# A change to a kernel

A Trainium2 kernel in raw Bass. Each change is traced through the code before it is run; then its result is given, and at the end why.

## The inputs

The reference program's inputs, by name, type and shape:

~~~text
x: float32 [32, 64, 128]
ctx_768: float32 [32, 64, 96]
L0_attn_key_param_tokens: float32 [512, 128]
L0_attn_value_param_tokens: float32 [512, 128]
L0_xattn_Wq: float32 [128, 1024]
L0_xattn_Wk: float32 [96, 1024]
L0_xattn_Wv: float32 [96, 1024]
L0_xattn_Wo: float32 [1024, 128]
L0_xattn_bo: float32 [128]
L0_ffn_W1: float32 [8, 128, 512]
L0_ffn_b1: float32 [8, 512]
L0_ffn_W2: float32 [8, 512, 128]
L0_ffn_b2: float32 [8, 128]
L0_ffn_Wr: float32 [128, 8]
L0_ffn_br: float32 [8]
~~~

## The kernel

This version passes the check below. Parts that the changes do not touch are left out, as marked.

~~~python
import math
from contextlib import ExitStack
import concourse.bass as bass
from concourse import mybir
ALU = mybir.AluOpType
ACT = mybir.ActivationFunctionType
F32 = mybir.dt.float32
F32R = mybir.dt.float32r
BF16 = mybir.dt.bfloat16
I32 = mybir.dt.int32
U32 = mybir.dt.uint32
AX = mybir.AxisListType
P = 128
EPS = 1e-5
def build_program(nc, x, ctx, key, value, wq, wk, wv, wo, bo, w1, b1, w2, b2, wr, br, out):
    B, L, D = x.shape
    C = ctx.shape[2]
    S = key.shape[0]
    INNER = wq.shape[1]
    DH = 64
    H = INNER // DH
    HP = H // 2
    E, _, F = w1.shape
    T = B * L
    NT = T // P
    SC = S // P
    FC = F // P
    NB = T // 512
    CB = T // 256
    assert D == P and L == DH and H * DH == INNER and T % 512 == 0
    U = 6
    TILES = NT + E - 1
    ROUNDS = -(-TILES // U)
    LAST = TILES - U * (ROUNDS - 1)
    REGION = T + P
    SPARE = TILES - NT
    PADS = 3
    ROW = D + 4
    GATE, TOKEN = D, D + 1
    EW = F + FC + D
    SCALE = 1.0 / 8.0
# ... lines 42 to 44 left out
    routed = nc.dram_tensor("routed_rows", [E * REGION + SPARE * P, ROW], F32).ap()
    es = ExitStack()
    with es:
        def sb(name, shape, dt=F32):
            return es.enter_context(nc.sbuf_tensor(name, shape, dt))
        def pb(name, shape):
            return es.enter_context(nc.psum_tensor(name, shape, F32))
        def sem(name):
            return es.enter_context(nc.semaphore(name))
# ... lines 54 to 119 left out
        r2 = sb("r2", [P, D])
# ... lines 121 to 154 left out
        def part(*shape):
            size = math.prod(shape)
            at, taken[0] = taken[0], taken[0] + size
            assert taken[0] <= 2 * H * 256
            flat = kf[:, at:at + size]
            if len(shape) == 1:
                return flat
            if len(shape) == 2:
                return flat.rearrange("p (a n) -> p a n", n=shape[1])
            return flat.rearrange("p (a c n) -> p a c n", c=shape[1], n=shape[2])
# ... lines 165 to 186 left out
        def o2_of(p):
            return o2_lasts[p - NT] if isinstance(p, int) and p >= NT - 2 else o2_bank
# ... lines 189 to 212 left out
        pt_ready, pt_ok, o2_ps = sem("pt_ready"), sem("pt_ok"), sem("o2_ps")
        r2_ok, st2_ok, mv2_ok, ve2_ok, rs2_ok, x2_ok = (sem("r2_ok"), sem("st2_ok"), sem("mv2_ok"), sem("ve2_ok"),
                                                          sem("rs2_ok"), sem("x2_ok"))
        x2t_ps, x2t_ok, lg_ps, lg_ok, lmax_ok, lidx_ok, lidf_ok, oh_ok, ld_ok, lsum_ok = (
            sem("x2t_ps"), sem("x2t_ok"), sem("lg_ps"), sem("lg_ok"), sem("lmax_ok"), sem("lidx_ok"),
            sem("lidf_ok"), sem("oh_ok"), sem("ld_ok"), sem("lsum_ok"))
        rank_ps, place_ok, seen_up, placed_ok, placed2, row_ok, pos_ok = (
            sem("rank_ps"), sem("place_ok"), sem("seen_up"), sem("placed_ok"), sem("placed2"), sem("row_ok"), sem("pos_ok"))
        scat_ok = [sem("scat_ok0"), sem("scat_ok1")]
        count_ps, tab, table_ok = sem("count_ps"), sem("tab"), sem("table_ok")
# ... lines 223 to 230 left out
        CONSTS = 12
        def wait(eng, s, n):
            if not isinstance(n, int) or n > 0:
                eng.wait_ge(s, n)
        def waits_apart(eng, *waits):
            counts = [n if isinstance(n, int) else eng.to_reg(n) for _, n in waits]
            eng.wait_ge(const_ok, 1)
            for (s, _), n in zip(waits, counts):
                wait(eng, s, n)
        def tiles(eng, slot):
            for u in range(U):
                slot(0, u)
            with eng.Fori(1, ROUNDS - 1) as i:
                for u in range(U):
                    slot(i, u)
            for u in range(LAST):
                slot(ROUNDS - 1, u)
        KEYS, VALUES = "keys", "values"
# ... lines 249 to 251 left out
        OPEN = len(opening)
# ... lines 253 to 255 left out
        def shared(g):
            return g[1] == VALUES and g[2] % 2 == 0
        SHARED = sum(map(shared, opening))
        def kz_of(at):
            return ring[(at if at == 0 else at + 2) % 5]
        HALVES = (ring[1], ring[2])
        GROUP_BEFORE = (-5, -2, -1, 0, None, None, 1, 2)
        HALF_BEFORE = (-4, -3)
        def places(s, last):
            if not last or s == 0:
                return list(enumerate((even, odd)[s % 2]))
            return list(enumerate((1, VALUES, g) for g in (4, 6, 5, 7))) if s == 1 else []
        GROUPS = 16 * CB
        def z_copy(copy, bank, q, g, b, h2, *how):
            pair, four = g[2] // 4, g[2] % 4
            src = bank[L * b:L * (b + 1), 256 * h2:256 * (h2 + 1)].rearrange("p (c d) -> p c d", d=D)
            return copy(z_all[L * h2:L * (h2 + 1), q, pair, b, 2 * four:2 * four + 2, :], src, *how)
        def ahead(i, u, n):
            if isinstance(i, int) and U * i + u + n >= TILES:
                return None
            return i + (u + n) // U, (u + n) % U
        def back(i, u, n):
            return (i, u - n) if u >= n else (i - 1, u - n + U)
# ... lines 279 to 305 left out
            def ctx_load(n, slot):
                sp.wait_ge(ctxt_ps, n - 1)
                sp.dma_start(ctx_in[:, slot, :, :],
                             cf[bass.ds(n * 256, 256), :].rearrange("(c p) d -> p c d", p=P)
                             ).then_inc(ctx_in_ok[slot], 16)
# ... lines 311 to 322 left out
            def tile_load(i, u):
                wait(sp, token_ok, U * i + u - U + 1)
                at = sp.value_load(row_of[0:1, bass.ds(U * i + u, 1)], min_val=0,
                                   max_val=E * REGION + (SPARE - 1) * P)
                sp.dma_start(xs[:, u, :], routed[bass.ds(at, P), :]).then_inc(xs_ok[u], 16)
# ... lines 328 to 364 left out
            def norm_inverses(n):
                pl.wait_ge(ssv_ok, n + 1)
                wait(pl, r1_ok, n)
                g.tensor_tensor(inv[:, :], ssv[:, :], minus_half[:, :], ALU.pow).then_inc(inv_ok, 1)
            def scales1(n):
                pl.wait_ge(mv1_ok, n + 1)
                g.tensor_tensor(ve1[:, :], mv1[:, :, 1], eps[:, :], ALU.add).then_inc(ve1_ok, 1)
                pl.wait_ge(ve1_ok, n + 1)
                wait(pl, x1_ok, n)
                g.tensor_tensor(rs1[:, :], ve1[:, :], minus_half[:, :], ALU.pow).then_inc(rs1_ok, 1)
            def add_bias(n):
                pl.wait_ge(x1_ok, n + 1)
                g.tensor_tensor(x1b_all[:, 4 * n:4 * n + 4, :], x1[:, n % 2, :, :],
                                bo_all[:, :].unsqueeze(1).broadcast_to([P, 4, D]), ALU.add).then_inc(x1b_ok, 1)
# ... lines 379 to 384 left out
            def x1t_copy(p, s):
                wait(pl, s_ready, p - 1)
                src = x1t_all[:, P * p:P * (p + 1)] if isinstance(p, int) else x1t_all[:, bass.ds(p * P, P)]
                g.tensor_copy(x1t[:, s % 2, :], src).then_inc(x1t_ok, 1)
            def rstd(p):
                pl.wait_ge(mv2_ok, p + 1)
                g.tensor_tensor(ve2[:, :], mv2[:, 1:2], eps[:, 0:1], ALU.add).then_inc(ve2_ok, 1)
                pl.wait_ge(ve2_ok, p + 1)
                g.tensor_tensor(rs2[:, :], ve2[:, :], minus_half[:, 0:1], ALU.pow).then_inc(rs2_ok, 1)
            def scatter(p, s):
                if isinstance(p, int) and p == NT - 2:
                    pl.wait_ge(pad_ok, 16 * E)
                waits_apart(pl, (row_ok, p + 1), (pos_ok, p + 1))
                g.indirect_dma_start(out=routed,
                                     out_offset=bass.IndirectOffsetOnAxis(ap=posi[:, s % 2:s % 2 + 1].bitcast(U32), axis=0),
                                     in_=row[:, s % 2, :], in_offset=None, bounds_check=last_routed,
                                     oob_is_err=False).then_inc(scat_ok[s % 2], 16)
            def slot(p, s, last=False):
                if not (isinstance(p, int) and p == 0):
                    scatter(p - 1, s - 1)
                x1t_copy(p + 2, s)
                rstd(p)
# ... lines 407 to 421 left out
            def scatter_out(i, u):
                waits_apart(pl, (o3_ok, U * i + u + 1))
                g.indirect_dma_start(out=of,
                                     out_offset=bass.IndirectOffsetOnAxis(ap=token[:, u, :].bitcast(U32), axis=0),
                                     in_=ot[:, u, :], in_offset=None, bounds_check=last_token,
                                     oob_is_err=False).then_inc(out_ok[u], 16)
            def slot(i, u):
                if not (isinstance(i, int) and U * i + u < 2):
                    scatter_out(*back(i, u, 2))
                pl.wait_ge(ve3_ok, U * i + u + 1)
                g.tensor_tensor(rs3[:, u % 3, :], ve3[:, u % 3, :], minus_half[:, 0:1], ALU.pow).then_inc(rs3_ok, 1)
# ... lines 433 to 436 left out
        def _(pe):
# ... lines 438 to 443 left out
            def x_transposes(n):
                pe.wait_ge(x_in_ok[n], 16)
                wait(pe, x_lo_ok, n)
                for c in range(4):
                    t = nc.tensor.transpose(bank[1][:, P * c:P * (c + 1)], x_in[:, n, c, :], ident[:, :])
                t.then_inc(xt_ps, 1)
# ... lines 450 to 465 left out
            def square_sums(n):
                pe.wait_ge(sqsum_ok, 3 * (n + 1))
                wait(pe, ssv_ok, n)
                for t in range(4):
                    m = mm(bank[6][:, t:t + 1], ss_sb[:, n % 2, P * t:P * (t + 1)], ones[:, :], start=True, stop=True)
                m.then_inc(ss_ps, 1)
            def gather(n):
                pe.wait_ge(gelu_ok, SC * (n + 1))
                wait(pe, r1_ok, n - 1)
                if n == 0:
                    pe.wait_ge(value_in_ok, 16)
                for t in range(4):
                    for c in range(SC):
                        m = mm(bank[4 + n % 2][:, P * t:P * (t + 1)], g_sb[:, n % 2, c, P * t:P * (t + 1)],
                               value_in[:, c, :], start=(c == 0), stop=(c == SC - 1))
                m.then_inc(o1_ps, 1)
            def x1_transposes(n):
                pe.wait_ge(x1_ok, n + 1)
                wait(pe, x1t_all_ok, n)
                for c in range(4):
                    t = nc.tensor.transpose(bank[7][:, P * c:P * (c + 1)], x1[:, n % 2, c, :], ident[:, :])
                t.then_inc(x1t_ps, 1)
# ... lines 488 to 510 left out
                for c in range(4):
                    at = (4 * (i % 2) + c) * P
                    t = nc.tensor.transpose(bank[i % 4][:, P * c:P * c + rows], w[:, at:at + P], ident[0:rows, 0:rows])
                t.then_inc(wt_ps, 1)
            for i in range(4):
                weight_transposes(i)
            def products(what, i):
                half, h2 = i // 2, i % 2
                o = (a_bank, b_bank)[what][i]
                if what and i < 2:
                    pe.wait_ge(wt_ok, 5 + i)
                elif what and i == 2:
                    pe.wait_ge(ssv_ok, NB)
                elif what:
                    pe.wait_ge(a_lo_ok, 4)
                elif i < 2:
                    pe.wait_ge(gelu_ok, SC * NB)
                else:
                    pe.wait_ge(r1_ok, NB)
                for c in range(4):
                    hp = 4 * half + c
                    rows = slice(DH * h2, DH * (h2 + 1))
                    left = (wkt, wvt)[what][rows, hp, :]
                    right = (wqt, wo_in)[what][rows, hp, :]
                    m = mm(o[0:C, P * c:P * (c + 1)], left, right, start=True, stop=True)
                m.then_inc(ab_ps, 1)
            def ctx_transposes(n, slot, p=None):
                pe.wait_ge(ctx_in_ok[slot], 8 * (n - slot) + 16)
                wait(pe, ctxt_ok, n)
                if p is None:
                    pe.wait_ge(x1t_all_ok, NB - 1)
                else:
                    pe.wait_ge(r2_ok, p + 1)
                for c in range(2):
                    t = nc.tensor.transpose(bank[7][0:C, P * c:P * (c + 1)], ctx_in[:, slot, c, :], ident[:, :])
                t.then_inc(ctxt_ps, 1)
            def group(o, block, q, g):
                if g[1] == KEYS:
                    if g[2] == 0:
                        pe.wait_ge(ctxt_lo_ok, block + 1)
                    for c in range(2):
                        ah, al = a_hi[:, c, g[2], :], a_lo[:, c, g[2], :]
                        half = o[:, 256 * c:256 * (c + 1)]
                        mm(half, ah, ctxt_hi[:, q, :], start=True, stop=False)
                        mm(half, ah, ctxt_lo[:, q, :], start=False, stop=False)
                        m = mm(half, al, ctxt_hi[:, q, :], start=False, stop=True)
                else:
                    pair, four = g[2] // 4, g[2] % 4
                    hi, lo = ctxt_hi[:, q, P * pair:P * (pair + 1)], ctxt_lo[:, q, P * pair:P * (pair + 1)]
                    bh, bl = b_hi[:, :, 2 * four:2 * four + 2, :], b_lo[:, :, 2 * four:2 * four + 2, :]
                    o = o.rearrange("p (a c d) -> p a c d", a=2, c=2)
                    mm(o, hi, bh, start=True, stop=False)
                    mm(o, hi, bl, start=False, stop=False)
                    m = mm(o, lo, bh, start=False, stop=True)
                m.then_inc(kz_ps, 1)
            def group_left(p, s, was, last):
                before = opening[-8:] if isinstance(p, int) and p == 0 else [g for _, g in places(s + 1, False)]
                both = before + [g for _, g in places(s, last)]
                wait(pe, kz_ok, OPEN + 8 * p + was + 1)
                if shared(both[8 + was]):
                    wait(pe, z_ok, SHARED + 2 * p + sum(map(shared, both[:8 + was + 1])) - sum(map(shared, before)))
            def slot_group(p, s, at, g, last):
                if GROUP_BEFORE[at] is not None:
                    group_left(p, s, GROUP_BEFORE[at], last)
                group(kz_of(at), blk(p) + g[0], (s // 2 + g[0]) % 2, g)
            def opening_group(n):
                g, was = opening[n], n - 5
                if was >= 0:
                    wait(pe, kz_ok, was + 1)
                    if shared(opening[was]):
                        wait(pe, z_ok, sum(map(shared, opening[:was + 1])))
                elif n < 3:
                    pe.wait_ge(a_lo_ok, n + 1)
                else:
                    pe.wait_ge(b_lo_ok, 4)
                group(ring[n % 5], g[0], g[0], g)
            def cross_scores(p, s):
                q, j = s // 2 % 2, s % 2
                pe.wait_ge(x1t_ok, p + 1)
                wait(pe, sub_ok, p)
                pe.wait_ge(kz_ok, 8 if isinstance(p, int) and p == 0
                           else OPEN + 8 * (p - j - 2) + even.index((1, KEYS, 7)) + 1)
                for half in range(2):
                    for b in range(2):
                        at = P * j + L * b
                        m = mm(bank[half][L * b:L * (b + 1), :].rearrange("q (h k) -> q h k", k=L),
                               x1t[:, s % 2, L * b:L * (b + 1)], kp_all[:, q, 8 * half:8 * half + 8, at:at + L],
                               start=True, stop=True)
                m.then_inc(s_ready, 1)
            def prob_transposes(p, s, last, halves=(0, 1)):
                pe.wait_ge(pn_ok, p + 1)
                for half in halves:
                    if not (last and s >= 2):
                        group_left(p, s, HALF_BEFORE[half], last)
                    for c in range(HP // 2):
                        at = HP * half + 2 * c
                        t = nc.tensor.transpose(HALVES[half][:, P * c:P * (c + 1)],
                                                pn_sb[:, at:at + 2, :].rearrange("p a k -> p (a k)"), ident[:, :])
                    t.then_inc(pt_ready, 1)
            def attend(p, s):
                q, j = s // 2 % 2, s % 2
                o = o2_of(p)
                if not (isinstance(p, int) and p >= NT - 2):
                    wait(pe, place_ok, p)
                if isinstance(p, int) and p < 2:
                    pe.wait_ge(kz_ok, OPEN)
                else:
                    pe.wait_ge(kz_ok, GROUPS if isinstance(p, int) and p == NT - 1 else OPEN + 8 * (p - 1) - j)
                pe.wait_ge(z_ok, 2 * p + 2)
                if isinstance(p, int) and p == NT - 2:
                    group_left(NT - 3, 1, 1, last=True)
                for c in range(HP):
                    if c % (HP // 2) == 0:
                        pe.wait_ge(pt_ok, 2 * p + 2 * c // HP + 1)
                    for b in range(2):
                        m = mm(o[L * b:L * (b + 1), :], pt_sb[:, c, L * b:L * (b + 1)],
                               z_all[:, q, j, b, c, :], start=(c == 0), stop=(c == HP - 1))
                m.then_inc(o2_ps, 1)
            def x2_transpose(p, j, has_ctx):
                pe.wait_ge(x2_ok, p + 1)
                if isinstance(p, int) and p == NT - 2:
                    pe.wait_ge(pad_at_ok, 1)
                if has_ctx is not None:
                    pe.wait_ge(ctxt_ok, has_ctx + 1)
                nc.tensor.transpose(bank[7][:, 0:P], row[:, j, 0:D], ident[:, :]).then_inc(x2t_ps, 1)
            def router_logits(p):
                pe.wait_ge(x2t_ok, p + 1)
                mm(lg_bank, x2t[:, :], wr_sb[:, :], start=True, stop=True).then_inc(lg_ps, 1)
            def ranks(p):
                pe.wait_ge(oh_ok, p + 1)
                wait(pe, seen_up, p)
                o = rank_bank
                mm(o, before_b[:, :], oh_b[:, :], start=True, stop=False)
                mm(o, ones_b[:, :], seen_b[:, :], start=False, stop=True).then_inc(rank_ps, 1)
            def expert_counts(pairs):
                pe.wait_ge(seen_up, pairs)
                mm(rank_bank, ones_b[:, :], seen_b[:, :], start=True, stop=True).then_inc(count_ps, 1)
            def slot(p, s, last=False):
                j = s % 2
                def kz(*at):
                    for place, g in places(s, last):
                        if place in at and not (last and s == 1 and place >= 2):
                            slot_group(p, s, place, g, last)
                cross_scores(p + 1, s + 1)
                kz(0)
                if not (isinstance(p, int) and p == 0):
                    ranks(p - 1)
                prob_transposes(p, s, last)
                kz(1, 2)
                attend(p, s)
                kz(3)
                has_ctx = j == 0 and not last
                if has_ctx:
                    ctx_transposes(blk(p) + 2, (s // 2) % 2, p)
                kz(4, 5, 6)
                if last and s == 1:
                    cross_scores(NT - 1, 3)
                x2_transpose(p, j, blk(p) + 2 if has_ctx else None)
                kz(7)
                router_logits(p)
            def blk(p):
                return p // 2 if isinstance(p, int) else blk_of[0]
            blk_of = [None]
            x1_transposes(NB - 2)
            weight_transposes(4)
            weight_transposes(5)
            pe.wait_ge(wt_ok, 4)
            for i in range(4):
                products(0, i)
            ctx_transposes(0, 0)
            pe.wait_ge(wt_ok, 6)
            products(1, 0)
            products(1, 1)
            products(1, 2)
            ctx_transposes(1, 1)
            products(1, 3)
            pe.wait_ge(small_in_ok, 64)
            pe.wait_ge(b_lo_ok, 1)
            nc.tensor.transpose(bank[0][:, 0:E * FC], b1_in[:, :], ident[0:E * FC, 0:E * FC]).then_inc(b1t_ps, 1)
            pe.wait_ge(ctxt_ok, 2)
            x1_transposes(NB - 1)
            for n in range(9):
                opening_group(n)
            cross_scores(0, 0)
            for n in range(9, OPEN):
                opening_group(n)
            for s in range(4):
                slot(s, s)
            with pe.Fori(1, NT // 4 - 1) as i:
                for s in range(4):
                    blk_of[0] = 2 * i + s // 2
                    slot(4 * i + s, s)
            slot(NT - 4, 0, last=True)
            slot(NT - 3, 1, last=True)
            prob_transposes(NT - 2, 2, last=True)
            attend(NT - 2, 2)
            ranks(NT - 3)
            (at5, values5), (at7, values7) = places(1, True)[2:]
            slot_group(NT - 3, 1, at5, values5, last=True)
            expert_counts(NT - 2)
            slot_group(NT - 3, 1, at7, values7, last=True)
            prob_transposes(NT - 1, 3, last=True, halves=(0,))
            x2_transpose(NT - 2, 0, None)
            prob_transposes(NT - 1, 3, last=True, halves=(1,))
            router_logits(NT - 2)
            attend(NT - 1, 3)
            ranks(NT - 2)
            x2_transpose(NT - 1, 1, None)
            router_logits(NT - 1)
            ranks(NT - 1)
            expert_counts(NT)
            def transpose_rows(i, u):
                pe.wait_ge(xs_ok[u], 16 * (i + 1))
                nc.tensor.transpose(bank[u % 2][:, 0:P], xs[:, u, 0:D], ident[:, :]).then_inc(xst_ps, 1)
            def hidden(i, u):
                t = U * i + u
                pe.wait_ge(ew_ok, t + 1)
                pe.wait_ge(xst_ok, t + 1)
                for c in range(FC):
                    m = mm(bank[2 + u % 2][:, P * c:P * (c + 1)], ew[:, u, P * c:P * (c + 1)], xst[:, u % 2, :],
                           start=True, stop=True)
                m.then_inc(h_ps, 1)
            def project(i, u, e):
                t = U * i + u
                pe.wait_ge(h_ok, FC * (t + 1))
                wait(pe, yb_ok, t - 1)
                for c in range(FC):
                    m = mm(bank[4 + u % 2][:, 0:D], ht[:, u % 2, c, :], w2_all[:, bass.ds(e, 1), c, :],
                           start=(c == 0), stop=(c == FC - 1))
                m.then_inc(y_ps, 1)
            def slot(i, u):
                e = pe.value_load(expert_of[0:1, bass.ds(U * i + u, 1)], min_val=0, max_val=E - 1)
                if ahead(i, u, 2):
                    transpose_rows(*ahead(i, u, 2))
                if ahead(i, u, 1):
                    hidden(*ahead(i, u, 1))
                project(i, u, e)
            pe.wait_ge(table_ok, 1)
            pe.wait_ge(experts_in_ok, 48)
            transpose_rows(0, 0)
            transpose_rows(0, 1)
            hidden(0, 0)
            tiles(pe, slot)
        @block.scalar
        def _(act):
            a = nc.scalar.activation
            def split_x(n):
                act.wait_ge(xt_ps, n + 1)
                wait(act, sc_ps, SC * n)
                a(x_hi, bank[1], ACT.Copy).then_inc(x_hi_ok, 1)
            def gelu(n, c):
                i = SC * n + c
                act.wait_ge(sc_ps, i + 1)
                if c == 0:
                    wait(act, o1_ps, n - 1)
                a(g_sb[:, n % 2, c, :], sc_bank[i % 3], ACT.Gelu).then_inc(gelu_ok, 1)
            def square(n, c):
                act.wait_ge(gelu_ok, SC * n + c + 1)
                wait(act, sqsum_ok, 3 * n)
                a(sq_sb[:, c, :], g_sb[:, n % 2, c, :], ACT.Square).then_inc(sq_ok, 1)
            def x1t_copy(n):
                act.wait_ge(x1t_ps, n + 1)
                a(x1t_all[:, 512 * n:512 * (n + 1)], bank[7], ACT.Copy).then_inc(x1t_all_ok, 1)
            act.wait_ge(seen_ok, 5)
            a(table_in[:, :], eps[:, 0:1], ACT.Gelu)
            split_x(0)
            for n in range(NB):
                for c in range(SC):
                    gelu(n, c)
                    if 1 <= c < 3:
                        square(n, c - 1)
                if n + 1 < NB:
                    split_x(n + 1)
                square(n, 2)
                square(n, 3)
                if n >= 2:
                    x1t_copy(n - 2)
            for i in range(6):
                act.wait_ge(wt_ps, i + 1)
                dst, rows = ((wqt, P), (wkt, C), (wvt, C))[i // 2]
                a(dst[:, 4 * (i % 2):4 * (i % 2) + 4, :],
                  bank[i % 4].rearrange("p (c n) -> p c n", n=P)[:, :, 0:rows], ACT.Copy).then_inc(wt_ok, 1)
                if i == 3:
                    x1t_copy(NB - 2)
            def ab_copy(i):
                act.wait_ge(ab_ps, i + 1)
                half, h2 = i // 2 % 2, i % 2
                src = (a_bank + list(b_bank))[i][0:C, :].rearrange("c (a d) -> c a d", d=D)
                if i < 4:
                    a(a_hi[:, h2, 4 * half:4 * half + 4, :], src, ACT.Copy).then_inc(a_hi_ok, 1)
                else:
                    a(b_hi[:, h2, 4 * half:4 * half + 4, :], src, ACT.Copy).then_inc(b_ok, 1)
            def ctx_copy(n, slot):
                act.wait_ge(ctxt_ps, n + 1)
                a(ctxt[:, slot, :], bank[7][0:C, 0:256], ACT.Copy).then_inc(ctxt_ok, 1)
            for i in range(4):
                ab_copy(i)
            a(table_in[:, :], eps[:, 0:1], ACT.Exp)
            ctx_copy(0, 0)
            ab_copy(4)
            ab_copy(5)
            ctx_copy(1, 1)
            ab_copy(6)
            ab_copy(7)
            act.wait_ge(b1t_ps, 1)
            a(ew_all[:, :, F:F + FC], bank[0][:, 0:E * FC].rearrange("p (e c) -> p e c", c=FC), ACT.Copy
              ).then_inc(b1t_ok, 1)
            x1t_copy(NB - 1)
            def kz_copy(n, bank, q, g):
                act.wait_ge(kz_ps, n + 1)
                if g[1] == KEYS:
                    m = a(kp_all[:, q, 2 * g[2]:2 * g[2] + 2, :], bank.rearrange("p (c t) -> p c t", t=256),
                          ACT.Copy)
                else:
                    for b in ((1,) if shared(g) else (0, 1)):
                        for h2 in range(2):
                            m = z_copy(a, bank, q, g, b, h2, ACT.Copy)
                m.then_inc(kz_ok, 1)
            def exps(p):
                act.wait_ge(sub_ok, p + 1)
                wait(act, pn_ok, p)
                a(pe_sb[:, :, :], ps_sb[:, :, :], ACT.Exp, scale=SCALE).then_inc(exp_ok, 1)
            def gate_exp(p):
                act.wait_ge(ld_ok, p + 1)
                wait(act, row_ok, p)
                a(lexp[:, :], ld[:, :], ACT.Exp, accum_out=lsum[:, :]).then_inc(lsum_ok, 1)
            def prob_copy(p, halves=(0, 1)):
                for half in halves:
                    act.wait_ge(pt_ready, 2 * p + half + 1)
                    a(pt_sb[:, HP // 2 * half:HP // 2 * (half + 1), :],
                      HALVES[half].rearrange("p (c q) -> p c q", q=P), ACT.Copy).then_inc(pt_ok, 1)
            def x2t_copy(p):
                act.wait_ge(x2t_ps, p + 1)
                a(x2t[:, :], bank[7][:, 0:P], ACT.Copy).then_inc(x2t_ok, 1)
            def slot(p, s, n, last=False):
                def kz(*at):
                    for place, g in places(s, last):
                        if place in at and not (last and s == 1 and place >= 2):
                            kz_copy(OPEN + 8 * p + place, kz_of(place), (s // 2 + g[0]) % 2, g)
                if not (isinstance(p, int) and p == 0):
                    gate_exp(p - 1)
                kz(0)
                prob_copy(p)
                exps(p + 1)
                kz(1, 2, 3)
                if s % 2 == 0 and not last:
                    ctx_copy(n + 2, (s // 2) % 2)
                kz(4, 5)
                x2t_copy(p)
                kz(6, 7)
            for n, g in enumerate(opening):
                if n == 13:
                    exps(0)
                kz_copy(n, ring[n % 5], g[0], g)
            for s in range(4):
                slot(s, s, s // 2)
            with act.Fori(1, NT // 4 - 1) as i:
                for s in range(4):
                    slot(4 * i + s, s, 2 * i + s // 2)
            slot(NT - 4, 0, NT // 2 - 2, last=True)
            slot(NT - 3, 1, NT // 2 - 2, last=True)
            prob_copy(NT - 2)
            exps(NT - 1)
            gate_exp(NT - 3)
            for place, g in places(1, True)[2:]:
                kz_copy(OPEN + 8 * (NT - 3) + place, kz_of(place), (NT // 2 - 1) % 2, g)
            prob_copy(NT - 1, halves=(0,))
            x2t_copy(NT - 2)
            prob_copy(NT - 1, halves=(1,))
            gate_exp(NT - 2)
            x2t_copy(NT - 1)
            gate_exp(NT - 1)
            def transposed_copy(i, u):
                t = U * i + u
                act.wait_ge(xst_ps, t + 1)
                wait(act, h_ps, t - 1)
                a(xst[:, u % 2, :], bank[u % 2][:, 0:P], ACT.Copy).then_inc(xst_ok, 1)
            def gelus(i, u):
                t = U * i + u
                act.wait_ge(h_ps, t + 1)
                wait(act, y_ps, t - 1)
                for c in range(FC):
                    a(ht[:, u % 2, c, :], bank[2 + u % 2][:, P * c:P * (c + 1)], ACT.Gelu,
                      bias=ew[:, u, F + c:F + c + 1]).then_inc(h_ok, 1)
            def slot(i, u):
                if ahead(i, u, 2):
                    transposed_copy(*ahead(i, u, 2))
                if ahead(i, u, 1):
                    gelus(*ahead(i, u, 1))
            a(table_in[:, :], eps[:, 0:1], ACT.Gelu)
            transposed_copy(0, 0)
            transposed_copy(0, 1)
            gelus(0, 0)
            tiles(act, slot)
        @block.vector
        def _(dve):
            v = nc.vector
            dve.wait_ge(keyt_ps, 1)
            v.tensor_copy(key_hi, bank[0]).then_inc(key_hi_ok, 1)
            dve.wait_ge(key_hi_ok, 1)
            v.tensor_tensor(key_lo, bank[0], key_hi.bitcast(F32), ALU.subtract).then_inc(key_lo_ok, 1)
            def split_x(n):
                dve.wait_ge(x_hi_ok, n + 1)
                wait(dve, sc_ps, SC * n)
                v.tensor_tensor(x_lo, bank[1], x_hi.bitcast(F32), ALU.subtract).then_inc(x_lo_ok, 1)
            def mean_squares(n):
                dve.wait_ge(ss_ps, n + 1)
                wait(dve, inv_ok, n)
                v.tensor_scalar(ssv[:, :], bank[6][:, 0:4], 1.0 / S, None, ALU.mult).then_inc(ssv_ok, 1)
            def stats1(n):
                dve.wait_ge(inv_ok, n + 1)
                dve.wait_ge(o1_ps, n + 1)
                wait(dve, x1_ok, n)
                for t in range(4):
                    m = v.scalar_tensor_tensor(r1[:, t, :], bank[4 + n % 2][:, P * t:P * (t + 1)], inv[:, t:t + 1],
                                               x_in[:, n, t, :], ALU.mult, ALU.add)
                m.then_inc(r1_ok, 1)
                dve.wait_ge(r1_ok, n + 1)
                for t in range(4):
                    m = v.bn_stats(st1[:, t, :], r1[:, t, :])
                m.then_inc(st1_ok, 1)
                dve.wait_ge(st1_ok, n + 1)
                wait(dve, ve1_ok, n)
                for t in range(4):
                    m = v.bn_aggr(mv1[:, t, :], st1[:, t, :])
                m.then_inc(mv1_ok, 1)
            def norm1(n):
                dve.wait_ge(rs1_ok, n + 1)
                wait(dve, x1t_ps, n - 1)
                wait(dve, x1b_ok, n - 1)
                for t in range(4):
                    m = v.tensor_scalar(x1[:, n % 2, t, :], r1[:, t, :], mv1[:, t, 0:1], rs1[:, t:t + 1],
                                        ALU.subtract, ALU.mult)
                m.then_inc(x1_ok, 1)
            def add_squares(n, step):
                if step < 2:
                    dve.wait_ge(sq_ok, SC * n + 2 * step + 2)
                    v.tensor_tensor(sq2[:, step, :], sq_sb[:, 2 * step, :], sq_sb[:, 2 * step + 1, :], ALU.add
                                    ).then_inc(sqsum_ok, 1)
                else:
                    dve.wait_ge(sqsum_ok, 3 * n + 2)
                    wait(dve, ss_ps, n - 1)
                    v.tensor_tensor(ss_sb[:, n % 2, :], sq2[:, 0, :], sq2[:, 1, :], ALU.add).then_inc(sqsum_ok, 1)
            split_x(0)
            for n in range(NB):
                if n >= 2:
                    stats1(n - 2)
                add_squares(n, 0)
                if n >= 2:
                    norm1(n - 2)
                if n + 1 < NB:
                    split_x(n + 1)
                add_squares(n, 1)
                add_squares(n, 2)
                if n >= 1:
                    mean_squares(n - 1)
            stats1(NB - 2)
            mean_squares(NB - 1)
            norm1(NB - 2)
            stats1(NB - 1)
            def a_low(i):
                dve.wait_ge(a_hi_ok, i + 1)
                half, h2 = i // 2, i % 2
                v.tensor_tensor(a_lo[:, h2, 4 * half:4 * half + 4, :],
                                a_bank[i][0:C, :].rearrange("c (a d) -> c a d", d=D),
                                a_hi[:, h2, 4 * half:4 * half + 4, :].bitcast(F32), ALU.subtract).then_inc(a_lo_ok, 1)
            a_low(0)
            norm1(NB - 1)
            for i in range(1, 4):
                a_low(i)
            def split_ctx(n, slot):
                dve.wait_ge(ctxt_ok, n + 1)
                if not (isinstance(n, int) and n < 2):
                    dve.wait_ge(kz_ps, OPEN + 8 * (2 * n - 5) + 7)
                v.tensor_copy(ctxt_hi[:, slot, :], ctxt[:, slot, :]).then_inc(ctxt_hi_ok, 1)
                dve.wait_ge(ctxt_hi_ok, n + 1)
                v.tensor_tensor(ctxt_lo[:, slot, :], ctxt[:, slot, :], ctxt_hi[:, slot, :].bitcast(F32), ALU.subtract
                                ).then_inc(ctxt_lo_ok, 1)
            for i in range(4):
                if i % 2 == 0:
                    split_ctx(i // 2, i // 2)
                dve.wait_ge(b_ok, i + 1)
                half, h2 = i // 2, i % 2
                v.tensor_tensor(b_lo[:, h2, 4 * half:4 * half + 4, :],
                                b_bank[i][0:C, :].rearrange("c (a d) -> c a d", d=D),
                                b_hi[:, h2, 4 * half:4 * half + 4, :].bitcast(F32), ALU.subtract).then_inc(b_lo_ok, 1)
            def z_part(n, bank, q, g):
                dve.wait_ge(kz_ps, n + 1)
                z_copy(v.tensor_copy, bank, q, g, 0, 0)
                z_copy(v.tensor_copy, bank, q, g, 0, 1).then_inc(z_ok, 1)
            def heads(t):
                return t[:, :].unsqueeze(2).broadcast_to([P, H, L])
            def maxes(p):
                dve.wait_ge(s_ready, p + 1)
                v.reduce_max(smax[:, :], s_ps, AX.X).then_inc(max_ok, 1)
            def subtract_max(p):
                dve.wait_ge(max_ok, p + 1)
                wait(dve, exp_ok, p)
                v.tensor_tensor(ps_sb[:, :, :], s_ps, heads(smax), ALU.subtract).then_inc(sub_ok, 1)
            def sums(p):
                dve.wait_ge(exp_ok, p + 1)
                v.reduce_sum(psum_l[:, :], pe_sb[:, :, :], AX.X).then_inc(sum_ok, 1)
            def reciprocals(p):
                dve.wait_ge(sum_ok, p + 1)
                v.reciprocal(pinv[:, :], psum_l[:, :]).then_inc(pinv_ok, 1)
            def normalise(p):
                dve.wait_ge(pinv_ok, p + 1)
                wait(dve, pt_ready, 2 * p)
                v.tensor_tensor(pn_sb[:, :, :], pe_sb[:, :, :], heads(pinv), ALU.mult).then_inc(pn_ok, 1)
            def at(tensor, p):
                return tensor[:, p, :] if isinstance(p, int) else tensor[:, bass.ds(p, 1), :]
            def add_x1(p):
                dve.wait_ge(o2_ps, p + 1)
                v.tensor_tensor(r2[:, :], o2_of(p), at(x1b_all, p), ALU.add).then_inc(r2_ok, 1)
            def stats2(p):
                dve.wait_ge(r2_ok, p + 1)
                v.bn_stats(st2[:, :], r2[:, :]).then_inc(st2_ok, 1)
                waits_apart(dve, (x2_ok, p), (st2_ok, p + 1))
                v.bn_aggr(mv2[:, :], st2[:, :]).then_inc(mv2_ok, 1)
            def norm2(p, s):
                dve.wait_ge(rs2_ok, p + 1)
                if not (isinstance(p, int) and p < 2):
                    dve.wait_ge(scat_ok[s % 2], 8 * (p - s % 2))
                v.tensor_scalar(row[:, s % 2, 0:D], r2[:, :], mv2[:, 0:1], rs2[:, :], ALU.subtract, ALU.mult
                                ).then_inc(x2_ok, 1)
            def choose(p):
                dve.wait_ge(lg_ps, p + 1)
                v.tensor_tensor(lg[:, :], lg_bank, br_all[:, :], ALU.add).then_inc(lg_ok, 1)
                waits_apart(dve, (lg_ok, p + 1))
                v.max(lmax[:, :], lg[:, :]).then_inc(lmax_ok, 1)
                waits_apart(dve, (lmax_ok, p + 1))
                v.max_index(lidx[:, :], lmax[:, :], lg[:, :]).then_inc(lidx_ok, 1)
                v.tensor_scalar(ld[:, :], lg[:, :], lmax[:, 0:1], None, ALU.subtract).then_inc(ld_ok, 1)
                dve.wait_ge(lidx_ok, p + 1)
                v.tensor_copy(lidf[:, :], lidx[:, 0:1]).then_inc(lidf_ok, 1)
                dve.wait_ge(lidf_ok, p + 1)
                wait(dve, rank_ps, p)
                v.tensor_scalar(oh_b[:, :], expert_no[:, :], lidf[:, :], None, ALU.is_equal).then_inc(oh_ok, 1)
            def read_ranks(p):
                dve.wait_ge(rank_ps, p + 1)
                v.tensor_tensor(place[:, :], rank_bank, region_base[:, :], ALU.add).then_inc(place_ok, 1)
                v.tensor_tensor(seen_b[:, :], seen_b[:, :], oh_b[:, :], ALU.add).then_inc(seen_up, 1)
            def finish_row(p, s):
                dve.wait_ge(place_ok, p + 1)
                v.tensor_tensor(placed[:, :], place[:, :], oh_b[:, :], ALU.mult).then_inc(placed_ok, 1)
                dve.wait_ge(lsum_ok, p + 1)
                v.reciprocal(row[:, s % 2, GATE:GATE + 1], lsum[:, :])
                src = token_no[:, p:p + 1] if isinstance(p, int) else token_no[:, bass.ds(p, 1)]
                v.tensor_copy(row[:, s % 2, TOKEN:TOKEN + 1].bitcast(I32), src).then_inc(row_ok, 1)
                dve.wait_ge(placed_ok, p + 1)
                v.reduce_sum(posf[:, :], placed[:, :], AX.X).then_inc(placed2, 1)
                dve.wait_ge(placed2, p + 1)
                v.tensor_copy(posi[:, s % 2:s % 2 + 1], posf[:, :]).then_inc(pos_ok, 1)
            def slot(p, s, n, last=False):
                first = isinstance(p, int) and p == 0
                def z_at(which):
                    mine = [(at, g) for at, g in places(s, last) if shared(g)]
                    if mine:
                        at, g = mine[which]
                        z_part(OPEN + 8 * p + at, kz_of(at), (s // 2 + g[0]) % 2, g)
                maxes(p + 1)
                if not first:
                    read_ranks(p - 1)
                subtract_max(p + 1)
                z_at(0)
                if not first:
                    finish_row(p - 1, (s - 1) % 2)
                sums(p + 1)
                add_x1(p)
                reciprocals(p + 1)
                stats2(p)
                if s % 2 == 1:
                    z_at(1)
                norm2(p, s)
                normalise(p + 1)
                if s % 2 == 0:
                    z_at(1)
                if s % 2 == 0 and not last:
                    split_ctx(n + 2, (s // 2) % 2)
                if last and s == 1:
                    maxes(NT - 1)
                    subtract_max(NT - 1)
                choose(p)
            mine = [n for n, g in enumerate(opening) if shared(g)]
            def opening_part(i):
                z_part(mine[i], ring[mine[i] % 5], 0, opening[mine[i]])
            opening_part(0)
            maxes(0)
            subtract_max(0)
            opening_part(1)
            sums(0)
            opening_part(2)
            reciprocals(0)
            normalise(0)
            opening_part(3)
            for s in range(4):
                slot(s, s, s // 2)
            with dve.Fori(1, NT // 4 - 1) as i:
                for s in range(4):
                    slot(4 * i + s, s, 2 * i + s // 2)
            slot(NT - 4, 0, NT // 2 - 2, last=True)
            slot(NT - 3, 1, NT // 2 - 2, last=True)
            sums(NT - 1)
            add_x1(NT - 2)
            read_ranks(NT - 3)
            stats2(NT - 2)
            reciprocals(NT - 1)
            dve.wait_ge(count_ps, 1)
            v.tensor_tensor(pad_at[:, :], rank_bank[0:1, :], region_base[0:1, :], ALU.add).then_inc(pad_at_ok, 1)
            normalise(NT - 1)
            norm2(NT - 2, 2)
            finish_row(NT - 3, 1)
            choose(NT - 2)
            add_x1(NT - 1)
            stats2(NT - 1)
            read_ranks(NT - 2)
            finish_row(NT - 2, 0)
            norm2(NT - 1, 3)
            choose(NT - 1)
            read_ranks(NT - 1)
            finish_row(NT - 1, 1)
            steps = [0]
            def step(ins):
                steps[0] += 1
                ins.then_inc(tab, 1)
                dve.wait_ge(tab, steps[0])
            dve.wait_ge(count_ps, 2)
            dve.wait_ge(seen_ok, 6)
            counts = rank_bank[0:1, :]
            step(v.tensor_scalar(n_int[:, :], counts, float(P - 1), None, ALU.add))
            step(v.tensor_scalar(n_sh[:, :], n_int[:, :], 7, None, ALU.logical_shift_right))
            step(v.tensor_copy(tiles_e[:, :], n_sh[:, :]))
            step(v.tensor_scalar(tl_skip[:, :], tiles_e[:, :], -float(P), float(REGION), ALU.mult, ALU.add))
            step(v.tensor_tensor(tl_mul[:, :, :], tiles_e[:, :].unsqueeze(1).broadcast_to([1, E, E]),
                                 le_expert[:, :, :], ALU.mult))
            step(v.reduce_sum(tl_end[:, :], tl_mul[:, :, :], AX.X))
            wide = [1, TILES, E]
            step(v.tensor_tensor(past[:, :, :], tl_end[:, :].unsqueeze(1).broadcast_to(wide), tile_no[:, :, :],
                                 ALU.is_le))
            step(v.reduce_sum(past_n[:, :], past[:, :, :], AX.X))
            step(v.tensor_scalar(expert_of[:, :], past_n[:, :], float(E - 1), None, ALU.min))
            step(v.tensor_tensor(skip[:, :, :], past[:, :, :], tl_skip[:, :].unsqueeze(1).broadcast_to(wide),
                                 ALU.mult))
            step(v.reduce_sum(skip_n[:, :], skip[:, :, :], AX.X))
            v.tensor_tensor(row_of[:, :], skip_n[:, :], tile_row[:, :], ALU.add).then_inc(table_ok, 1)
            dve.wait_ge(table_ok, 1)
            dve.wait_ge(experts_in_ok, 48)
            dve.wait_ge(b1t_ok, 1)
            def expert_load(i, u):
                return dve.value_load(expert_of[0:1, bass.ds(U * i + u, 1)], min_val=0, max_val=E - 1)
            def expert_copy(i, u, e):
                wait(dve, h_ok, FC * (U * i + u - U + 1))
                v.tensor_copy(ew[:, u, :], ew_all[:, bass.ds(e, 1), :]).then_inc(ew_ok, 1)
            def scales3(i, u):
                waits_apart(dve, (st3_ok, U * i + u + 1))
                v.bn_aggr(mv3[:, u % 3, :], st3[:, u % 3, :]).then_inc(mv3_ok, 1)
            def add_eps3(i, u):
                dve.wait_ge(mv3_ok, U * i + u + 1)
                v.tensor_tensor(ve3[:, u % 3, :], mv3[:, u % 3, 1:2], eps[:, 0:1], ALU.add).then_inc(ve3_ok, 1)
            def norm3(i, u):
                dve.wait_ge(rs3_ok, U * i + u + 1)
                v.tensor_scalar(ot[:, u, :], r3[:, u % 3, :], mv3[:, u % 3, 0:1], rs3[:, u % 3, :],
                                ALU.subtract, ALU.mult).then_inc(o3_ok, 1)
            def slot(i, u):
                t, b = U * i + u, u % 2
                after = ahead(i, u, 4)
                if after:
                    e = expert_load(*after)
                dve.wait_ge(y_ps, t + 1)
                v.tensor_tensor(yb[:, b, :], bank[4 + b][:, 0:D], ew[:, u, F + FC:EW], ALU.add).then_inc(yb_ok, 1)
                if not (isinstance(i, int) and t < 1):
                    scales3(*back(i, u, 1))
                if after:
                    expert_copy(*after, e)
                if not (isinstance(i, int) and t < 1):
                    add_eps3(*back(i, u, 1))
                dve.wait_ge(yb_ok, t + 1)
                v.scalar_tensor_tensor(r3[:, u % 3, :], yb[:, b, :], xs[:, u, GATE:GATE + 1], xs[:, u, 0:D],
                                       ALU.mult, ALU.add).then_inc(r3_ok, 1)
                if not (isinstance(i, int) and i == 0):
                    dve.wait_ge(out_ok[u], 16 * i)
                v.tensor_copy(token[:, u, :], xs[:, u, TOKEN:TOKEN + 1]).then_inc(token_ok, 1)
                if not (isinstance(i, int) and t < 2):
                    norm3(*back(i, u, 2))
                dve.wait_ge(r3_ok, t + 1)
                v.bn_stats(st3[:, u % 3, :], r3[:, u % 3, :]).then_inc(st3_ok, 1)
            for u in range(4):
                expert_copy(0, u, expert_load(0, u))
            tiles(dve, slot)
            scales3(ROUNDS - 1, LAST - 1)
            add_eps3(ROUNDS - 1, LAST - 1)
            norm3(ROUNDS - 1, LAST - 2)
            norm3(ROUNDS - 1, LAST - 1)
_INS = ["x", "ctx_768", "L0_attn_key_param_tokens", "L0_attn_value_param_tokens", "L0_xattn_Wq", "L0_xattn_Wk",
        "L0_xattn_Wv", "L0_xattn_Wo", "L0_xattn_bo", "L0_ffn_W1", "L0_ffn_b1", "L0_ffn_W2", "L0_ffn_b2",
        "L0_ffn_Wr", "L0_ffn_br"]
def kernel(**inputs):
    import numpy as np
    import concourse.bacc as bacc
    from concourse import mybir as mb
    from concourse.bass_utils import run_bass_kernel_spmd
    nc = bacc.Bacc("TRN2", target_bir_lowering=False, num_devices=1)
    arrays, args = {}, []
    for name in _INS:
        a = np.ascontiguousarray(inputs[name])
        arrays[f"in_{name}"] = a
        args.append(nc.dram_tensor(f"in_{name}", a.shape, mb.dt.from_np(a.dtype), kind="ExternalInput").ap())
    args.append(nc.dram_tensor("out", (32, 64, 128), mb.dt.float32, kind="ExternalOutput").ap())
# ... lines 1219 to 1222 left out
~~~

## The check

Each version is built for the chip and then run in the instruction-level simulator with its race detector on. The run must end, and the outputs must be finite and agree with the reference within bounds. A version can fail by a data race, a semaphore race, a deadlock, NaN or inf, wrong values, a read of memory that it has not written, or a refusal by the build. The simulator fills memory that was never written with NaN and refuses most reads of bytes that still belong to an earlier tile.

## Change 1, to the kernel above

~~~diff
--- before.py
+++ after.py
@@ -597,9 +597,9 @@
                                x1t[:, s % 2, L * b:L * (b + 1)], kp_all[:, q, 8 * half:8 * half + 8, at:at + L],
                                start=True, stop=True)
                 m.then_inc(s_ready, 1)
-            def prob_transposes(p, s, last, halves=(0, 1)):
+            def prob_transposes(p, s, last):
                 pe.wait_ge(pn_ok, p + 1)
-                for half in halves:
+                for half in range(2):
                     if not (last and s >= 2):
                         group_left(p, s, HALF_BEFORE[half], last)
                     for c in range(HP // 2):
@@ -709,12 +709,12 @@
             slot_group(NT - 3, 1, at5, values5, last=True)
             expert_counts(NT - 2)
             slot_group(NT - 3, 1, at7, values7, last=True)
-            prob_transposes(NT - 1, 3, last=True, halves=(0,))
+            prob_transposes(NT - 1, 3, last=True)
+            attend(NT - 1, 3)
             x2_transpose(NT - 2, 0, None)
-            prob_transposes(NT - 1, 3, last=True, halves=(1,))
             router_logits(NT - 2)
-            attend(NT - 1, 3)
             ranks(NT - 2)
+            pe.wait_ge(place_ok, NT - 1)
             x2_transpose(NT - 1, 1, None)
             router_logits(NT - 1)
             ranks(NT - 1)
@@ -834,8 +834,8 @@
                 act.wait_ge(ld_ok, p + 1)
                 wait(act, row_ok, p)
                 a(lexp[:, :], ld[:, :], ACT.Exp, accum_out=lsum[:, :]).then_inc(lsum_ok, 1)
-            def prob_copy(p, halves=(0, 1)):
-                for half in halves:
+            def prob_copy(p):
+                for half in range(2):
                     act.wait_ge(pt_ready, 2 * p + half + 1)
                     a(pt_sb[:, HP // 2 * half:HP // 2 * (half + 1), :],
                       HALVES[half].rearrange("p (c q) -> p c q", q=P), ACT.Copy).then_inc(pt_ok, 1)
@@ -874,9 +874,8 @@
             gate_exp(NT - 3)
             for place, g in places(1, True)[2:]:
                 kz_copy(OPEN + 8 * (NT - 3) + place, kz_of(place), (NT // 2 - 1) % 2, g)
-            prob_copy(NT - 1, halves=(0,))
+            prob_copy(NT - 1)
             x2t_copy(NT - 2)
-            prob_copy(NT - 1, halves=(1,))
             gate_exp(NT - 2)
             x2t_copy(NT - 1)
             gate_exp(NT - 1)
@@ -1111,21 +1110,22 @@
             slot(NT - 4, 0, NT // 2 - 2, last=True)
             slot(NT - 3, 1, NT // 2 - 2, last=True)
             sums(NT - 1)
-            add_x1(NT - 2)
             read_ranks(NT - 3)
-            stats2(NT - 2)
             reciprocals(NT - 1)
+            normalise(NT - 1)
             dve.wait_ge(count_ps, 1)
             v.tensor_tensor(pad_at[:, :], rank_bank[0:1, :], region_base[0:1, :], ALU.add).then_inc(pad_at_ok, 1)
-            normalise(NT - 1)
+            add_x1(NT - 2)
+            stats2(NT - 2)
+            finish_row(NT - 3, 1)
             norm2(NT - 2, 2)
-            finish_row(NT - 3, 1)
-            choose(NT - 2)
+            dve.wait_ge(x2_ok, NT - 1)
             add_x1(NT - 1)
             stats2(NT - 1)
+            choose(NT - 2)
+            norm2(NT - 1, 3)
             read_ranks(NT - 2)
             finish_row(NT - 2, 0)
-            norm2(NT - 1, 3)
             choose(NT - 1)
             read_ranks(NT - 1)
             finish_row(NT - 1, 1)
~~~

### Trace

1. The hunks in order.
 - PE `prob_transposes`: the `halves` argument goes and both halves always run. Touches `HALVES` = ring[1], ring[2] and `pt_ready`.
 - PE tail: both transpose halves of NT-1, then `attend(NT-1)`, now precede `x2_transpose(NT-2)`. `pe.wait_ge(place_ok, NT - 1)` is new before `x2_transpose(NT-1)`.
 - ACT `prob_copy`: the argument goes. Touches `pt_sb`, `pt_ok`.
 - ACT tail: both copies of NT-1 precede `x2t_copy(NT-2)`.
 - DVE tail: `normalise(NT-1)` moves up, `add_x1(NT-2)` and `stats2(NT-2)` move after `pad_at`, `finish_row(NT-3)` goes before `norm2(NT-2)`. A wait `x2_ok >= NT-1` is new, `add_x1/stats2(NT-1)` precede `choose(NT-2)`, and `norm2(NT-1)` precedes `read_ranks(NT-2)` and `finish_row(NT-2)`.

2. Half order. All other calls used both halves by default, so the loops `for half in range(2)` are the same there. For NT-1, PE increments `pt_ready` to 2NT-1 and 2NT; ACT waits `2 * p + half + 1`, the same values. `attend(NT-1)` waits `pt_ok` 2NT-1 and 2NT. Counts agree.

3. Does a transpose of NT-1 overwrite bytes still being copied? `attend(NT-2)` waited for `pt_ok` 2NT-2, so both copies of NT-2 out of ring[1] and ring[2] are finished. The groups between them have places 2 and 3, because `places(1, True)` enumerates four entries: `kz_of(2)` = ring[4], `kz_of(3)` = ring[0]. Neither is a half bank. `pt_sb` is rewritten only after a `pt_ready` that follows `attend(NT-2)` on PE; the Trainium skill says that matmuls complete in program order. Closed.

4. Wait chain from the start of the tail. DVE `sums(NT-1)` needs `exps(NT-1)`, which needs `subtract_max(NT-1)` from `slot(NT-3)`. `read_ranks(NT-3)` needs `rank_ps` NT-2, given by `ranks(NT-3)` after `attend(NT-2)`; that needs only `prob_copy(NT-2)` and `z_ok` 2NT-2. `normalise(NT-1)` needs `pt_ready` 2NT-2, from `prob_transposes(NT-2)`. `count_ps` 1 needs `seen_up` NT-2, from `read_ranks(NT-3)`, and a ring copy made by ACT. ACT reaches that copy after `gate_exp(NT-3)`, whose `ld_ok` NT-2 and `row_ok` NT-3 come from `slot(NT-3)`. No cycle here.

5. Chain in the middle. `attend(NT-1)` needs `kz_ok` GROUPS, `z_ok` 2NT and `pt_ok`. The last shared parts are both in DVE `slot(NT-3)`, and the last ring copies precede `prob_copy(NT-1)` on ACT. `pn_ok` NT comes from the early `normalise`. Then DVE `add_x1(NT-1)` waits `o2_ps` NT. It stands before `choose(NT-2)`, yet PE gives `o2_ps` NT before it asks for `x2_ok` NT-1, so `choose` is not needed. `norm2(NT-2)` and the new `x2_ok` wait stand before it on DVE and need only `rs2_ok` NT-1 and `scat_ok[0]`. Closed.

6. Does Pool supply `rs2_ok` NT before it needs `finish_row(NT-2)`? DVE now runs `norm2(NT-1, 3)` before `finish_row(NT-2, 0)`. If Pool issued `scatter(NT-2)` (waiting `row_ok` NT-1) before `rstd(NT-1)`, this would be a cycle. The Pool tail is not in the printed lines. The passing code gives a constraint: its DVE ran `norm2(NT-2)` before `finish_row(NT-3)`, so Pool must run `rstd(NT-2)` before `scatter(NT-3)`; the body of the printed `slot`, which scatters first, cannot serve there. The tail is therefore a special order with rstd first for NT-2. For NT-1 either order fits the old code; the printed lines show no cycle. This remains a residual doubt.

7. `r2` has one buffer. `add_x1(NT-1)` rewrites what `norm2(NT-2)` reads. One removed separator was `choose(NT-2)`, whose `lg_ps` wait implied `x2_ok`. `dve.wait_ge(x2_ok, NT - 1)` replaces it. `st2` is rewritten by `stats2(NT-1)`: `x2_ok` NT-1 implies `rs2_ok`, hence `mv2_ok` NT-1, hence the read of `st2` finished. `bn_aggr` waits `x2_ok` NT-1 for `mv2`. Pool rewrites `rs2` only after `mv2_ok` NT, which is later than `x2_ok` NT-1. Closed.

8. `row` and `posi`. `norm2(NT-1, 3)` waits `scat_ok[1]` 8(NT-2), all odd scatters through NT-3. That scatter needs `finish_row(NT-3)`, already earlier on DVE. `norm2(NT-2)` waits 8(NT-2) on `scat_ok[0]`, the even scatters through NT-4, and `finish_row(NT-2)` writes slot 0 later. The gate and token columns are disjoint from 0:D. Closed.

9. `oh_b`, `place`, `ld`, `lsum`. `finish_row(NT-3)` reads `oh_b` before `choose(NT-2)` writes it, with `placed_ok` waited. Its `lsum_ok` NT-2 wait also ends `gate_exp(NT-3)`'s read of `ld` before `choose(NT-2)`. `read_ranks(NT-2)` rewrites `place` after the `placed_ok` wait. `choose(NT-1)` still follows `finish_row(NT-2)`. `seen_b` changes after `rank_ps` NT-1, later than the first `expert_counts`.

10. PSUM bank sharing for the small tiles. The waits in `attend` (`place_ok`) and in `x2_transpose` (`pad_at_ok`) suggest that `rank_bank` shares bank[7] with the transposes; its definition is left out. Under that reading `x2_transpose(NT-1)` used to be protected because `x2_ok` NT came after `read_ranks(NT-2)`. Now `norm2(NT-1)` is first, so the read of `rank_bank` could meet the transpose. The added `pe.wait_ge(place_ok, NT - 1)` holds PE: `place_ok` NT-1 is exactly `read_ranks(NT-2)`. It needs `ranks(NT-2)`, issued just before, so no cycle. `x2_transpose(NT-2)` still waits for `pad_at`, which follows `read_ranks(NT-3)`. `router_logits` waits for `x2t_ok`, `ranks` for `oh_ok`. Closed.

11. The final output banks. `attend(NT-1)` may now run while `add_x1(NT-2)` reads `o2_lasts[-2]`; before, `x2_transpose(NT-2)` stood between. The Trainium skill states that a PE write and a DVE read of one bank and quadrant collide. If both entries lay in one bank this would be a race. The definition is left out. `group_left(NT-3, 1, 1)` ties the first to `kz_of(1)` = ring[3]; `o2_lasts` holds separate entries per tile. The second cannot be in bank[7] with `lg_bank`, because the old `attend(NT-1)` ran beside `choose(NT-2)`. Distinct banks fit best, but the printed lines do not prove it.

12. Is the second output bank free earlier? All ring copies are waited through `kz_ok` GROUPS and `z_ok` 2NT. If it is bank[0] or bank[1], `pn_ok` NT implies `subtract_max(NT-1)` is finished with the scores. Only ring[1] and ring[2] carry the transposes, and those precede `attend(NT-1)` in both versions.

13. ACT `gate_exp(NT-2)` waits `ld_ok` NT-1 and `row_ok` NT-2; `finish_row(NT-3)` has given the latter, and `choose(NT-2)` precedes `finish_row(NT-2)` on DVE. `x2t_copy(NT-2)` after both probability copies needs `x2t_ps` NT-1, issued after `attend(NT-1)`, which needs those copies and the `kz_ok` and `z_ok` counts of step 5. No cycle.

14. Weighing. Values are unchanged in arithmetic. The two explicit waits cover two of the orders that the move removes. The riskiest new access is the bank write of `x2_transpose(NT-1)` against the `rank_bank` read, closed by `pe.wait_ge(place_ok, NT - 1)`. The doubts left are a shared bank in `o2_lasts` and the Pool tail order. The forecast is a pass.

Verdict before the run: it passes the check (chance of passing: 77 in 100).

### Result

The version passed the check.

## Why change 1 passed

A near version failed with a data race:

~~~text
RaceCondition: Single-core race (core 0)
WRITE(r2) without proper synchronization with prior op READ(r2) which is DVE instruction #497, but this WRITE is only synchronized with DVE instructions through #495.
Prior Instruction I-5108 : DVE TensorScalarPtr wait:S[scat_ok0]>=112 out=[dt.float32@row_set:[[264, 128], [1, 128]]] in=[dt.float32@r2_set:[[128, 128], [1, 128]], dt.float32@mv2_set:[[2, 128], [1, 1]], dt.float32@rs2_set:[[1, 128], [1, 1]]] op0=AluOpType.subtract reverse0=False op1=AluOpType.mult reverse1=False apply_transpose=False is_tensor_scalar_addr=False is_scalar_tensor_tensor=False is_tensor_tensor_scan=False negate_second_output=False  update:S[x2_ok]++1
[cut]
~~~

From that version to this one:

~~~diff
--- before.py
+++ after.py
@@ -1120,4 +1120,5 @@
             finish_row(NT - 3, 1)
             norm2(NT - 2, 2)
+            dve.wait_ge(x2_ok, NT - 1)
             add_x1(NT - 1)
             stats2(NT - 1)
~~~

The rule is in the code and the message: `r2` is one buffer, so `add_x1(NT-1)` may write it only after `norm2(NT-2)` has read it.

`norm2(NT-2)` ends in `.then_inc(x2_ok, 1)`. In the kernel before the change, `choose(NT-2)` stood between the two. Its wait `lg_ps` >= NT-1 depended on `router_logits`, `x2t_copy` and `x2_transpose`, which waits `x2_ok` NT-1. The change moves `choose(NT-2)` below `add_x1(NT-1)`, whose own wait, `o2_ps` NT, comes from an `attend` that the change also moves ahead of `x2_transpose(NT-2)` on PE, so that it no longer needs that `x2_ok`. Only `dve.wait_ge(x2_ok, NT - 1)` orders the pair now.

The near version lacks exactly that line. Its message names the read: a DVE TensorScalarPtr on `r2_set`, waiting `scat_ok0` >= 112 and updating `x2_ok`. With T = 32 × 64 = 2048 and NT = 16, `8 * (p - s % 2)` for p = 14 is 112, so this is `norm2(NT-2)`. The message names only `r2` for the write; it is likely `add_x1(NT-1)`. Synchronisation reaches #495 and the read is #497. That likely fits the `reduce_sum` of `finish_row(NT-3)`, the last DVE result waited for, followed by the `posi` copy and then `norm2`.

The second new wait, `place_ok` NT-1, likely guards a shared bank; removing it is not run.

On a chip. No chip run of this version is shown, and a pass in the simulator leaves that open.

The trace in hindsight. Step 7 decided it: the wait on `x2_ok` replaces the removed separators for `r2`. Step 4 is false twice. "needs only `prob_copy(NT-2)` and `z_ok` 2NT-2": `attend(NT-2)` also waits `kz_ok`, up to OPEN + 8(NT-3) + 2, and its `group_left` waits `z_ok` SHARED + 2(NT-3) + 2, which is 2NT with the four shared opening parts, not 2NT-2. "ACT reaches that copy after `gate_exp(NT-3)`": before `expert_counts`, `slot_group` at place 2 waits `kz_ok` OPEN + 8(NT-3), a copy from ACT `slot(NT-4)`, earlier than `gate_exp(NT-3)`. Neither creates a cycle. Steps 6, 10 and 11 rested on left-out lines (Pool tail, `rank_bank`, `o2_lasts`, `lg_bank`). The pass settles for the simulator that the Pool order makes no deadlock and that no bank conflict was reported; it does not confirm the guessed bank map.

To carry over. When a reordering moves a step whose semaphore wait indirectly proved that a single buffer had been read, check that the next write of that buffer still waits for the reader's completion, even when both run on the Vector engine.
